# A change to a kernel

A Trainium2 kernel in raw Bass. Each change is traced through the code before it is run; then its result is given, and at the end why.

## The inputs

From the reference program:

~~~python
kernel_name = 'mk_lm_tower_d1_tok_ids768_r4_bd8a55'
~~~

The reference program's inputs, by name, type and shape:

~~~text
x: int32 [16, 128]
itok_BS_0_15: int32 [16, 128]
itok_BS_0_3: int32 [16, 128]
itok_BS_0_9999: int32 [16, 128]
itok_BS_0_2047: int32 [16, 128]
fside_BS_age_tau: float32 [16, 128]
fside_BS_delays_tau: float32 [16, 128]
L0_tok_word_table: float32 [8000, 192]
L0_tok_modalities_table: float32 [16, 192]
L0_tok_seg_table: float32 [4, 192]
L0_tok_npi_table: float32 [2500, 192]
L0_tok_posi_table: float32 [512, 192]
L0_tok_age_w: float32 [1, 191]
L0_tok_age_b: float32 [191]
L0_tok_age_w0: float32 [1, 1]
L0_tok_age_b0: float32 [1]
L0_tok_delay_w: float32 [1, 191]
L0_tok_delay_b: float32 [191]
L0_tok_delay_w0: float32 [1, 1]
L0_tok_delay_b0: float32 [1]
L0_tok_ln_gamma: float32 [192]
L0_tok_ln_beta: float32 [192]
L0_attn_qkv_w: float32 [576, 192]
L0_attn_qkv_b: float32 [576]
L0_attn_proj_w: float32 [192, 192]
L0_attn_proj_b: float32 [192]
L0_attn_q_norm_w: float32 [16]
L0_attn_k_norm_w: float32 [16]
L0_ffn_ln_w: float32 [192]
L0_ffn_w_router: float32 [192, 16]
L0_ffn_wi: float32 [16, 192, 768]
L0_ffn_wo: float32 [16, 768, 192]
~~~

## The kernel

This version passes the check below. Parts that the changes do not touch are left out, as marked.

~~~python
from contextlib import ExitStack
import concourse.bass as bass
from concourse import mybir
F32 = mybir.dt.float32
BF16 = mybir.dt.bfloat16
I32 = mybir.dt.int32
U32 = mybir.dt.uint32
ALU = mybir.AluOpType
ACT = mybir.ActivationFunctionType
AX = mybir.AxisListType.X
P = 128
NSEQ = 16
D = 192
HALF = D // 2
HEADS = 12
HD = D // HEADS
GROUPS = 3
CHUNKS = HEADS // GROUPS
HPAD = 32
NE = 16
CAP = 64
FF = 768
FC = FF // P
SLOTS = NSEQ * CAP
BT = P // 2
SPLIT = SLOTS // BT
NLISTS = NE * SPLIT
D2 = D - P
WI2 = FF // 2
WI_COLS = FF + WI2
WO_COLS = FC * D
WCOL = WI_COLS + WO_COLS
REST = (slice(D2, P), slice(0, D2))
REST_D = (slice(P, D), slice(0, D2))
GW = GROUPS * HPAD
MODAL_V, SEG_V, WORD_V, NPI_V, POS_V = 16, 4, 8000, 2500, 512
T2V = D - 1
NPAIR = NSEQ // 2
NBLK = NSEQ * P // BT + NE
NTILE = NBLK // 2
ROW = 2 * D + 1
BIG = float(1 << 20)
RSQRT_BITS = 1597463007.0
ROUND = 12582912.0
TWO_PI = 6.283185307179586
TWO_PI_HI = 6.28125
TWO_PI_LO = TWO_PI - TWO_PI_HI
# ... lines 48 to 56 stand in the diff
    with ctx:
        def sb(name, shape, dt=F32):
            return ctx.enter_context(nc.sbuf_tensor(name, shape, dt))
        sems = {}
        def sem(name):
            if name not in sems:
                sems[name] = ctx.enter_context(nc.semaphore("s_" + name))
            return sems[name]
        weights = sb("weights", [P, NE * WCOL])
        w_by_expert = weights[:, :].rearrange("p (e c) -> p e c", e=NE)
        shared = sb("shared", [P, SHARED])
        def carver(ap, start, end):
            at = [start]
            def carve(cols):
                a = at[0]
                at[0] += cols
# ... lines 73 to 90 stand in the diff
        pvT = [share_a(HEADS * HPAD) for _ in range(2)]
        nT = oT
# ... lines 93 to 100 stand in the diff
        o_sb = [share_a(D) for _ in range(2)]
        hid = share_b(FF)
        hidT = share_b(FC * P)
        res = [share_b(D) for _ in range(2)]
        gT = share_b(2 * P)
        grow = [share_b(ROW) for _ in range(4)]
        ident = sb("ident", [P, P])
        identb = sb("identb", [P, 3, P], BF16)
        guard16 = [sb(f"guard16{u}", [P, GW], BF16) for u in range(2)]
        guardT = [sb(f"guardT{u}", [GW, P], BF16) for u in range(2)]
        wrout = sb("wrout", [HALF, 2, NE])
        vectors = sb("vectors", [P, 7, D])
        t2v_w, t2v_b = vectors[:, 0:2, :], vectors[:, 2:4, :]
        gamma_bc, beta_bc, lnw_bc = (vectors[:, k, :] for k in (4, 5, 6))
        tau = sb("tau", [P, 2, NSEQ])
        ids = sb("ids", [P, NSEQ, 4], I32)
        pair_table = shared[0:MODAL_V * SEG_V, 0:2 * D]
        rawid = shared[:, 2 * D:2 * D + 5 * NSEQ].bitcast(I32).rearrange("p (k n) -> p k n", k=5)
        wrapped = shared[:, 2 * D + 5 * NSEQ:2 * D + 10 * NSEQ].rearrange("p (k n) -> p k n", k=5)
        qk_norm = sb("qk_norm", [GW, 2])
        qk_scale = sb("qk_scale", [GW, 1])
        mhalf = sb("mhalf", [P, 2])
        expert_iota = sb("expert_iota", [P, NE])
        token_iota = sb("token_iota", [P, NSEQ])
        pair_small = sb("small", [P, 2, 160])
        small = [pair_small[:, u, :] for u in range(2)]
        ms_qk = sb("ms_qk", [P, 2, 2 * HEADS])
        rs_qk = sb("rs_qk", [P, 2, 2 * HEADS])
        nr_qk = sb("nr_qk", [P, 2, 2 * HEADS])
        idx4 = [sb(f"idx4{u}", [P, 4], I32) for u in range(2)]
        slots = sb("slot_i", [P, 2], I32)
        slot_i = [slots[:, u:u + 1] for u in range(2)]
        tops = sb("top_i", [P, 2, 8], U32)
        top_i = [tops[:, u, :] for u in range(2)]
        onehot16 = [sb(f"onehot16{u}", [P, NE], BF16) for u in range(2)]
        total = sb("total", [P, NE])
        no_token = shared[:, 1152:1152 + P].bitcast(I32)
        tok_col = [sb(f"tok_col{u}", [P, 1], I32) for u in range(2)]
        list_edge = sb("list_edge", [P, SPLIT])
        plan = shared[:, 5888:6288]
        blk_idx = sb("blk_idx", [P, NTILE])
        blk_pen = sb("blk_pen", [P, NTILE])
        blk_col = sb("blk_col", [P, NTILE], I32)
        blk_entry = sb("blk_entry", [P, NTILE], I32)
        blk_token = sb("blk_token", [P, NTILE], I32)
        half_pos = sb("half_pos", [P, 1])
        low_half = sb("low_half", [P, 1])
        oidx = [sb(f"oidx{u}", [P, 1], I32) for u in range(2)]
        psum = [ctx.enter_context(nc.psum_tensor(f"psum{u}", [P, 4, 512], F32)) for u in range(2)]
        psum_s = [psum[u][:, 0:3, :] for u in range(2)]
        psum_m = [psum[u][:, 3, :] for u in range(2)]
        def cols(tile, start, n):
            return tile[:, start:start + n]
        def both(start):
            return pair_small[:, :, start]
        STATS, MV, RSTD1, MV2, RSTD2, MV3, RSTD3, SSQ, RSTDN = 0, 8, 10, 12, 14, 16, 18, 20, 22
        NMR1, NMR2, NMR3, STATS3, RSUM, TOP, NEGTOP, EXPS, ZSUM, ONEH, SCR = 24, 25, 26, 28, 72, 84, 92, 93, 109, 110, 126
        TOPF, PRIO, BASE, KEEP, DEST, SPLITNO = 144, 145, 146, 147, 148, 149
        pair_dram = nc.dram_tensor("pair_rows", [MODAL_V * SEG_V, D], F32).ap()
        rows = nc.dram_tensor("token_rows", [NSEQ * P, ROW], F32).ap()
        lists = nc.dram_tensor("expert_lists", [BT * NLISTS, 1], I32).ap()
        def freed(eng, semaphore, value):
            if not isinstance(value, int) or value > 0:
                eng.wait_ge(semaphore, value)
        def seqs(i):
            return [(u, 2 * i + u) for u in range(2)]
        def further(i):
            return not isinstance(i, int) or i + 3 < NPAIR
        def phase_a(start, eng, back, route):
            start()
            back(0, True, True, False)
            with eng.Fori(1, NPAIR - 3) as i:
                back(i, True, True, True)
            back(NPAIR - 3, True, True, True)
# ... lines 175 to 182 stand in the diff
        @block.sync
        def _(sp):
            def load(name, dst, src):
                sp.dma_start(dst, src).then_inc(sem(name), 16)
            load("raw_ids", rawid[:, :, :], t["ids"].rearrange("k p n -> p k n"))
            load("pair_parts", pair_table[:, 0:D], t["modal_table"].unsqueeze(1).broadcast_to([MODAL_V, SEG_V, D]))
            load("pair_parts", pair_table[:, D:2 * D], t["seg_table"].unsqueeze(0).broadcast_to([MODAL_V, SEG_V, D]))
            load("vectors", tau[:, :, :], t["taus"].rearrange("k p n -> p k n"))
            load("vectors", vectors[:, :, :], t["vectors"].partition_broadcast(P))
            sp.wait_ge(sem("pair_sum"), 1)
            load("pair_stored", pair_dram, pair_table[:, 0:D])
            load("const", wqkv[0:HALF, 0, :], t["qkv_wT"][0:HALF, :])
            load("const", wqkv[0:HALF + 1, 1, :], t["qkv_wT"][HALF:D + 1, :])
            load("const", wproj[0:HALF, 0, :], t["proj_wT"][0:HALF, :])
            load("const", wproj[0:HALF + 1, 1, :], t["proj_wT"][HALF:D + 1, :])
            load("const", wrout[:, :, :], t["w_router"].rearrange("(k p) f -> p k f", p=HALF))
# ... lines 199 to 244 stand in the diff
            sp.wait_ge(sem("scattered0"), 16 * (NTILE // 2))
            sp.wait_ge(sem("scattered1"), 16 * (NTILE // 2))
        @block.gpsimd
        def _(pool):
            turn = {name: pool.alloc_register("turn_" + name) for name in ("idx4", "rp", "dest")}
            for name, first in (("idx4", 9), ("rp", 1), ("dest", 1)):
                pool.reg_mov(turn[name], first)
            def arrived(name, value):
                if isinstance(value, int):
                    pool.wait_ge(sem(name), value)
                else:
                    pool.wait_ge(sem(name), turn[name])
                    pool.reg_add(turn[name], turn[name], 1)
            nc.gpsimd.memset(ident[:, :], 0.0).then_inc(sem("g"), 1)
            nc.gpsimd.memset(identb[:, :, :], 1.0).then_inc(sem("g"), 1)
            pool.wait_ge(sem("g"), 2)
            nc.gpsimd.affine_select(out=ident[:, :], in_=ident[:, :], compare_op=ALU.not_equal, fill=1.0,
                                    base=0, pattern=[[-1, P]], channel_multiplier=1).then_inc(sem("ident"), 1)
            nc.gpsimd.affine_select(out=identb[:, 2, :], in_=identb[:, 2, :], compare_op=ALU.is_equal, fill=0.0,
                                    base=0, pattern=[[-1, P]], channel_multiplier=1).then_inc(sem("ident"), 1)
            nc.gpsimd.affine_select(out=identb[:, 0, :], in_=identb[:, 0, :], compare_op=ALU.is_ge, fill=0.0,
                                    base=0, pattern=[[1, P]], channel_multiplier=-1).then_inc(sem("ident"), 1)
            nc.gpsimd.memset(mhalf[:, :], -0.5).then_inc(sem("g"), 1)
            nc.gpsimd.iota(expert_iota[:, :], [[1, NE]], base=0, channel_multiplier=0,
                           allow_small_or_imprecise_dtypes=True).then_inc(sem("ident"), 1)
            nc.gpsimd.iota(token_iota[:, :], [[P, NSEQ]], base=0, channel_multiplier=1,
                           allow_small_or_imprecise_dtypes=True).then_inc(sem("ident"), 1)
            nc.gpsimd.iota(list_edge[:, :], [[BT, SPLIT]], base=BT, channel_multiplier=0,
                           allow_small_or_imprecise_dtypes=True).then_inc(sem("ident"), 1)
            nc.gpsimd.iota(blk_idx[:, :], [[2, NTILE]], base=0, channel_multiplier=0,
                           allow_small_or_imprecise_dtypes=True).then_inc(sem("ident"), 1)
            G = nc.gpsimd
            def gather_tables(i, u):
                n = 2 * i + u
                freed(pool, sem("summed"), 2 * i)
                G.tensor_copy(idx4[u][:, :], ids[:, bass.ds(n, 1), :].rearrange("p a k -> p (a k)")).then_inc(sem("idx4"), 1)
                arrived("idx4", n + 1)
                for k, table in enumerate((t["word_table"], t["npi_table"], t["posi_table"], pair_dram)):
                    if k == 3 and isinstance(i, int) and n == 0:
                        pool.wait_ge(sem("pair_stored"), 16)
                    G.indirect_dma_start(
                        out=terms[u][:, k * D:(k + 1) * D], out_offset=None, in_=table,
                        in_offset=bass.IndirectOffsetOnAxis(ap=idx4[u][:, k:k + 1], axis=0),
                    ).then_inc(sem(f"gathered{u}"), 16)
            def power(i, src, made, done):
                pool.wait_ge(sem(made), i + 1)
                G.tensor_tensor(both(src[1]), both(src[0]), mhalf[:, :], ALU.pow).then_inc(sem(done), 1)
            def embed(i):
                power(i, (MV + 1, RSTD1), "var1", "rstd1")
            def scale_shift(i):
                for u, n in seqs(i):
                    h = h_all[:, bass.ds(n * D, D)]
                    pool.wait_ge(sem("ident"), 7)
                    pool.wait_ge(sem("ln1a"), n + 1)
                    G.tensor_tensor(h, h, gamma_bc, ALU.mult).then_inc(sem("ln1b"), 1)
                for u, n in seqs(i):
                    h = h_all[:, bass.ds(n * D, D)]
                    pool.wait_ge(sem("ident"), 7)
                    pool.wait_ge(sem("ln1b"), n + 1)
                    G.tensor_tensor(h, h, beta_bc, ALU.add).then_inc(sem("h"), 1)
            def unrouted(i, u):
                n = 2 * i + u
                arrived("rp", n + 1)
                G.tensor_scalar(x2[u], row[u][:, 0:D], row[u][:, 2 * D:2 * D + 1], None, ALU.mult).then_inc(sem("rp_n"), 1)
                pool.wait_ge(sem("rp_n"), n + 1)
                G.tensor_tensor(x2[u], x2[u], row[u][:, D:2 * D], ALU.add).then_inc(sem("out0"), 1)
            def enlist(i, u):
                if u == 0:
                    arrived("dest", i + 1)
                G.indirect_dma_start(
                    out=lists, out_offset=bass.IndirectOffsetOnAxis(ap=slot_i[u], axis=0),
                    in_=tok_col[u][:, :], in_offset=None, bounds_check=BT * NLISTS - 1, oob_is_err=False,
                ).then_inc(sem("listed"), 16)
            def start():
                for i in range(2):
                    for u in range(2):
                        gather_tables(i, u)
                    embed(i)
                    if i == 0:
                        pool.wait_ge(sem("vectors"), 32)
# ... lines 325 to 334 left out
            def back(i, with_front, with_tok, with_route):
# ... lines 336 to 351 left out
                for u, n in seqs(i):
                    pool.wait_ge(sem("x2"), n + 1)
                    G.tensor_tensor(row[u][:, D:2 * D], x2[u], h1[u], ALU.add).then_inc(sem("base"), 1)
# ... lines 355 to 358 left out
            pool.wait_ge(sem("listed"), 16 * NSEQ)
            def list_tile(q):
                pool.wait_ge(sem("blk_entry"), 1)
                G.indirect_dma_start(
                    out=blk_token[:, q:q + 1], out_offset=None, in_=lists,
                    in_offset=bass.IndirectOffsetOnAxis(ap=blk_entry[:, q:q + 1], axis=0),
                ).then_inc(sem(f"blk_token{q % 4}"), 16)
            def gather_rows(q):
                pool.wait_ge(sem(f"blk_token{q % 4}"), 16 * (q // 4 + 1))
                G.indirect_dma_start(
                    out=grow[q % 4], out_offset=None, in_=rows,
                    in_offset=bass.IndirectOffsetOnAxis(ap=blk_token[:, q:q + 1], axis=0),
                ).then_inc(sem(f"rows{q % 4}"), 16)
            def scatter(q):
                pool.wait_ge(sem("res"), q + 1)
                G.indirect_dma_start(
                    out=out, out_offset=bass.IndirectOffsetOnAxis(ap=oidx[q % 2][:, :], axis=0),
                    in_=res[q % 2], in_offset=None, bounds_check=NSEQ * P - 1, oob_is_err=False,
# ... lines 377 to 379 left out
            pool.wait_ge(sem("out_plain"), 32 * (NSEQ - 2))
# ... lines 381 to 394 left out
        def _(act):
# ... lines 396 to 398 left out
            def sines(i):
                for u, n in seqs(i):
                    r = turns[u].rearrange("p (k d) -> p k d", k=2)
                    a = terms[u][:, 4 * D:6 * D].rearrange("p (k d) -> p k d", k=2)
                    act.wait_ge(sem("reduced"), n + 1)
                    S.activation(a[:, :, 0:T2V], r[:, :, 0:T2V], ACT.Sin).then_inc(sem("sin"), 1)
            def ln1(i):
                for u, n in seqs(i):
                    h = h_all[:, bass.ds(n * D, D)]
                    act.wait_ge(sem("nmr1"), i + 1)
                    normalize(h, h, u, RSTD1, NMR1).then_inc(sem("ln1a"), 1)
            def attn_in(i):
                for u, n in seqs(i):
                    act.wait_ge(sem("nmr2"), i + 1)
                    freed(act, sem("p_xT"), 2 * i)
                    normalize(xn[u], h_all[:, bass.ds(n * D, D)], u, RSTD2, NMR2).then_inc(sem("xn"), 1)
# ... lines 415 to 422 left out
            def values(i, u):
# ... lines 424 to 426 left out
                S.copy(v_aug[u].rearrange("p (h d) -> p h d", d=HPAD)[:, :, 0:HD],
                       psum_s[u][:, 1, 0:D].rearrange("p (h d) -> p h d", d=HD)).then_inc(sem("v"), 1)
            def copy_pv(i, u):
                act.wait_ge(sem("p_pv"), 2 * i + u + 1)
                S.copy(pvT[u], psum_m[u][:, 0:HEADS * HPAD]).then_inc(sem("pvT"), 1)
# ... lines 432 to 443 left out
            def exp_logits(i):
                for u, n in seqs(i):
                    act.wait_ge(sem("negtop"), i + 1)
                    act.wait_ge(sem("topi"), n + 1)
                    S.activation(cols(small[u], EXPS, NE), psum_m[u][:, LG:LG + NE], ACT.Exp,
# ... lines 449 to 473 left out
            def back(i, with_front, with_tok, with_route):
# ... lines 475 to 505 left out
                for u, n in seqs(i):
                    act.wait_ge(sem("nmr3"), i + 1)
                    freed(act, sem("out_plain"), 64 * i)
                    normalize(x2[u], h1[u], u, RSTD3, NMR3).then_inc(sem("x2"), 1)
                for u, n in seqs(i):
                    act.wait_ge(sem("x2"), n + 1)
                    S.activation(o_sb[u], x2[u], ACT.Square, accum_out=cols(small[u], SSQ + 1, 1)).then_inc(sem("ssq"), 1)
# ... lines 513 to 515 left out
            hid_ps = psum[0][:, 0:2, 0:WI2]
            hidT_ps = psum[1][:, 0:2, :].rearrange("p b c -> p (b c)")[:, 0:FC * P]
# ... lines 518 to 526 left out
            for u, n in seqs(NPAIR - 1):
# ... lines 528 to 530 left out
                act.dma_start(rows[n * P:(n + 1) * P, :], row[u]).then_inc(sem("rows_last"), 16)
            for u, n in seqs(NPAIR - 1):
                act.wait_ge(sem("out0"), n + 1)
                act.dma_start(out[n * P:(n + 1) * P, :], x2[u]).then_inc(sem("out_last"), 16)
# ... lines 535 to 545 left out
        def _(dve):
# ... lines 547 to 549 left out
            for u in range(2):
                for tile in (xT[u], oT[u]):
                    V.memset(tile[HALF:HALF + 1, :], 1.0).then_inc(sem("ones"), 1)
                V.memset(v_aug[u].rearrange("p (h d) -> p h d", d=HPAD)[:, :, HD:HD + 1], 1.0).then_inc(sem("ones"), 1)
                V.memset(v_aug[u].rearrange("p (h d) -> p h d", d=HPAD)[:, :, HD + 1:HPAD], 0.0).then_inc(sem("ones"), 1)
# ... lines 555 to 557 left out
            tables = list(enumerate((WORD_V, NPI_V, POS_V, MODAL_V, SEG_V)))
            for k, rows in tables:
                V.tensor_scalar(wrapped[:, k, :], rawid[:, k, :], 0.0, float(rows), ALU.is_lt, ALU.mult).then_inc(sem("wrap"), 1)
            for k, rows in tables:
                dve.wait_ge(sem("wrap"), k + 1)
                V.tensor_tensor(wrapped[:, k, :], wrapped[:, k, :], rawid[:, k, :], ALU.add).then_inc(sem("wrap"), 1)
            for k, rows in tables:
                dve.wait_ge(sem("wrap"), len(tables) + k + 1)
                V.tensor_scalar(wrapped[:, k, :], wrapped[:, k, :], 0.0, float(rows - 1), ALU.max, ALU.min).then_inc(sem("wrap"), 1)
# ... lines 567 to 581 left out
            def reduce_args(i):
                a = [terms[u][:, 4 * D:6 * D].rearrange("p (k d) -> p k d", k=2) for u in range(2)]
                for u, n in seqs(i):
                    freed(dve, sem("summed"), 2 * i)
                    for k in range(2):
                        V.scalar_tensor_tensor(a[u][:, k, :], t2v_w[:, k, :], tau[:, k, bass.ds(n, 1)], t2v_b[:, k, :],
                                               ALU.mult, ALU.add).then_inc(sem("arg"), 1)
                r = [turns[u].rearrange("p (k d) -> p k d", k=2) for u in range(2)]
# ... lines 590 to 596 left out
            def reduce_args_on(i):
                a = [terms[u][:, 4 * D:6 * D].rearrange("p (k d) -> p k d", k=2) for u in range(2)]
                r = [turns[u].rearrange("p (k d) -> p k d", k=2) for u in range(2)]
# ... lines 600 to 627 left out
            def h_of(u, n):
                return h_all[:, bass.ds(n * D, D)]
            def sum_terms(i):
                for u, n in seqs(i):
                    dve.wait_ge(sem("sin"), n + 1)
                    dve.wait_ge(sem(f"gathered{u}"), 64 * (i + 1))
                    V.tensor_tensor(terms[u][:, 0:3 * D], terms[u][:, 0:3 * D], terms[u][:, 3 * D:6 * D], ALU.add).then_inc(sem("added0"), 1)
                for u, n in seqs(i):
                    dve.wait_ge(sem("added0"), n + 1)
                    V.tensor_tensor(terms[u][:, 0:D], terms[u][:, 0:D], terms[u][:, D:2 * D], ALU.add).then_inc(sem("added1"), 1)
                for u, n in seqs(i):
                    dve.wait_ge(sem("added1"), n + 1)
                    V.tensor_tensor(h_of(u, n), terms[u][:, 0:D], terms[u][:, 2 * D:3 * D], ALU.add).then_inc(sem("summed"), 1)
                variance(i, h_of, "summed", "var1", STATS, MV, LN_EPS, "1")
# ... lines 642 to 644 left out
            def head_norm(i):
# ... lines 646 to 661 left out
                for u, n in seqs(i):
                    V.tensor_tensor(qk_pad[u].rearrange("p (h d) -> p h d", d=HPAD)[:, :, 0:HD],
                                    psum_s[u][:, 0, 0:2 * D].rearrange("p (h d) -> p h d", d=HD),
                                    rs_qk[:, u, :].unsqueeze(2).broadcast_to([P, 2 * HEADS, HD]), ALU.mult).then_inc(sem("qk"), 1)
            def guard(i, u):
                dve.wait_ge(sem("p_guard"), 2 * i + u + 1)
                V.tensor_reduce(guard16[u][:, :].rearrange("p (g c) -> p g c", c=HPAD)[:, :, 0:CHUNKS],
                                psum_s[u].rearrange("p g (c m) -> p g c m", m=P), AX,
                                ALU.max).then_inc(sem("guard"), 1)
            def attended(i, u):
                n = 2 * i + u
                pv = psum_m[u][:, 0:HEADS * HPAD].rearrange("p (h d) -> p h d", d=HPAD)
                dve.wait_ge(sem("p_pvback"), n + 1)
                freed(dve, sem("ssq"), 2 * i)
                V.reciprocal(cols(small[u], RSUM, HEADS), pv[:, :, HD]).then_inc(sem("rsum"), 1)
                dve.wait_ge(sem("rsum"), n + 1)
                V.tensor_tensor(o_sb[u].rearrange("p (h d) -> p h d", d=HD), pv[:, :, 0:HD],
                                cols(small[u], RSUM, HEADS).unsqueeze(2).broadcast_to([P, HEADS, HD]),
# ... lines 680 to 686 left out
            def experts_in(i):
                dve.wait_ge(sem("ssq"), 2 * i + 2)
                V.tensor_scalar(both(SSQ), both(SSQ + 1), 1.0 / D, RMS_EPS, ALU.mult, ALU.add).then_inc(sem("ssq_e"), 1)
                for u, n in seqs(i):
                    dve.wait_ge(sem("rstdn"), i + 1)
                    freed(dve, sem("out_plain"), 64 * i)
                    V.scalar_tensor_tensor(row[u][:, 0:D], x2[u], cols(small[u], RSTDN, 1), lnw_bc,
                                           ALU.mult, ALU.mult).then_inc(sem("normed"), 1)
            def choose(i):
                for u, n in seqs(i):
# ... lines 697 to 701 left out
                    V.max(cols(small[u], TOP, 8), psum_m[u][:, LG:LG + NE]).then_inc(sem("top"), 1)
                dve.wait_ge(sem("top"), 2 * i + 2)
                V.tensor_scalar(both(NEGTOP), both(TOP), -1.0, None, ALU.mult).then_inc(sem("negtop"), 1)
                for u, n in seqs(i):
                    s = small[u]
                    V.max_index(top_i[u], cols(s, TOP, 8), psum_m[u][:, LG:LG + NE]).then_inc(sem("topi"), 1)
# ... lines 708 to 710 left out
                for u, n in seqs(i):
                    V.tensor_scalar(cols(small[u], ONEH, NE), expert_iota[:, :], cols(small[u], TOPF, 1), None, ALU.is_equal).then_inc(sem("oneh"), 1)
                for u, n in seqs(i):
                    dve.wait_ge(sem("oneh"), n + 1)
                    V.tensor_copy(onehot16[u][:, :], cols(small[u], ONEH, NE)).then_inc(sem("oneh16"), 1)
            def place(i):
                for u, n in seqs(i):
                    s = small[u]
                    dve.wait_ge(sem("zsum"), n + 1)
                    V.reciprocal(row[u][:, 2 * D:2 * D + 1], cols(s, ZSUM, 1)).then_inc(sem("rp"), 1)
                    freed(dve, sem("listed"), 32 * i)
                    V.tensor_copy(tok_col[u][:, :], token_iota[:, bass.ds(n, 1)]).then_inc(sem("tokcol"), 1)
                    dve.wait_ge(sem("p_prio"), n + 1)
                    V.scalar_tensor_tensor(cols(s, SCR, NE), psum_m[u][:, LG + NE:LG + 2 * NE], 1.0, cols(s, ONEH, NE), ALU.mult, ALU.mult,
                                           accum_out=cols(s, PRIO, 1)).then_inc(sem("prio"), 1)
                    dve.wait_ge(sem("total"), n + 1)
                    V.scalar_tensor_tensor(cols(s, EXPS, NE), total[:, :], 1.0, cols(s, ONEH, NE), ALU.mult, ALU.mult,
                                           accum_out=cols(s, BASE, 1)).then_inc(sem("basep"), 1)
                    V.scalar_tensor_tensor(total[:, :], psum_m[u][:, LG + 2 * NE:LG + 3 * NE], float(CAP), total[:, :],
# ... lines 730 to 749 left out
            def start():
                reduce_args(0)
                reduce_args_on(0)
                sum_terms(0)
                shift(0, MV, RSTD1, NMR1, "1")
                second_norm(0)
                reduce_args(1)
                reduce_args_on(1)
                dve.wait_ge(sem("const"), 16 * N_CONST)
                V.scalar_tensor_tensor(qk_scale[:, :], qk_norm[:, 0:1], HD ** -0.5, qk_norm[:, 1:2], ALU.mult, ALU.mult).then_inc(sem("qk_scale"), 1)
                dve.wait_ge(sem("zeros"), 2)
                head_norm(0)
                sum_terms(1)
                shift(1, MV, RSTD1, NMR1, "1")
                dve.wait_ge(sem("zeros"), 4)
                guard(0, 0)
                guard(0, 1)
                second_norm(1)
                reduce_args(2)
                reduce_args_on(2)
            def route(i):
                choose(i)
                place(i)
            def back(i, with_front, with_tok, with_route):
                if with_tok:
                    sum_terms(i + 2)
                if with_route:
                    choose(i - 1)
                if with_tok:
                    shift(i + 2, MV, RSTD1, NMR1, "1")
                if with_route:
                    place(i - 1)
                if with_front:
                    head_norm(i + 1)
                attended(i, 0)
                attended(i, 1)
                if further(i):
                    reduce_args(i + 3)
                if with_tok:
                    second_norm(i + 2)
                if with_front:
                    guard(i + 1, 0)
                residual(i)
                shift(i, MV3, RSTD3, NMR3, "3")
                if with_front:
                    guard(i + 1, 1)
                if further(i):
                    reduce_args_on(i + 3)
                experts_in(i)
            phase_a(start, dve, back, route)
            steps = [0]
            def planned(ins):
                steps[0] += 1
                ins.then_inc(sem("plan"), 1)
                dve.wait_ge(sem("plan"), steps[0])
            dve.wait_ge(sem("total"), NSEQ + 1)
            dve.wait_ge(sem("halves"), 3)
            big, big2 = (shared[:, 4608 + 512 * k:4608 + 512 * k + NTILE * NE].rearrange("p (j e) -> p j e", e=NE) for k in range(2))
            nb, cum, ones = (cols(plan, a, NE) for a in (16, 32, 48))
            nth, ej, before, within, length, late = (cols(plan, 112 + 32 * a, NTILE) for a in range(6))
            over_k = shared[:, 5632:5632 + NE * SPLIT].rearrange("p (e k) -> p e k", k=SPLIT)
            def over(v):
                return v.unsqueeze(1).broadcast_to([P, NTILE, NE])
            planned(V.memset(ones, 1.0))
            planned(V.scalar_tensor_tensor(over_k, total[:, :].unsqueeze(2).broadcast_to([P, NE, SPLIT]), BT + 0.5,
                                           list_edge[:, :].unsqueeze(1).broadcast_to([P, NE, SPLIT]), ALU.add, ALU.is_gt))
            planned(V.tensor_reduce(nb, over_k, AX, ALU.add))
            planned(V.tensor_tensor_scan(cum, ones, nb, 0.0, ALU.mult, ALU.add))
            planned(V.tensor_scalar(nth, blk_idx[:, :], 1.0, cum[:, NE - 1:NE], ALU.add, ALU.min))
            planned(V.tensor_tensor(big, over(cum), nth.unsqueeze(2).broadcast_to([P, NTILE, NE]), ALU.is_lt))
            planned(V.tensor_reduce(ej, big, AX, ALU.add))
            planned(V.tensor_scalar(blk_col[:, :], ej, float(WCOL), None, ALU.mult))
            planned(V.tensor_tensor(big2, big, over(nb), ALU.mult))
            planned(V.tensor_reduce(before, big2, AX, ALU.add))
            planned(V.scalar_tensor_tensor(within, nth, 1.0, before, ALU.subtract, ALU.subtract))
            planned(V.scalar_tensor_tensor(length, ej, float(SPLIT), within, ALU.mult, ALU.add))
            planned(V.tensor_scalar(late, half_pos[:, 0:1].broadcast_to([P, NTILE]), float(NLISTS), None, ALU.mult))
            V.tensor_tensor(blk_entry[:, :], length, late, ALU.add).then_inc(sem("blk_entry"), 1)
            def take_weights(q, part):
                lo, hi = ((0, WI_COLS), (WI_COLS, WCOL))[part]
# ... lines 830 to 836 stand in the diff
            def columns(q):
                return [dve.value_load(blk_col[k * BT:k * BT + 1, q:q + 1], min_val=0, max_val=(NE - 1) * WCOL) for k in range(2)]
            def result(q):
                dve.wait_ge(sem(f"blk_token{q % 4}"), 16 * (q // 4 + 1))
                if q >= 2:
                    dve.wait_ge(sem(f"scattered{q % 2}"), 16 * (q // 2))
                V.tensor_tensor(oidx[q % 2][:, :], blk_token[:, q:q + 1], blk_pen[:, q:q + 1], ALU.add).then_inc(sem("oidx"), 1)
                dve.wait_ge(sem("b_y"), q + 1)
                dve.wait_ge(sem("oidx"), q + 1)
                g = grow[q % 4]
# ... lines 847 to 853 stand in the diff
            planned(V.tensor_tensor(big2, big, over(total[:, :]), ALU.mult))
            planned(V.tensor_reduce(length, big2, AX, ALU.add))
            planned(V.tensor_scalar(within, within, float(BT), half_pos[:, 0:1], ALU.mult, ALU.add))
            planned(V.tensor_tensor(within, within, length, ALU.is_ge))
            planned(V.tensor_tensor(late, blk_idx[:, :], nth, ALU.is_ge))
            planned(V.tensor_tensor(within, within, late, ALU.add))
            planned(V.tensor_scalar(blk_pen[:, :], within, BIG, None, ALU.mult))
            take_weights(0, 1)
            for q in range(NTILE):
                if q + 1 < NTILE:
                    at = columns(q + 1)
                    take_weights(q + 1, 0)
                if q >= 1:
                    result(q - 1)
                if q + 1 < NTILE:
                    take_weights(q + 1, 1)
            result(NTILE - 1)
        @block.tensor
        def _(pe):
            T = nc.tensor
            def halves(dst, src, done):
                T.transpose(dst(0), src[:, 0:HALF], ident[:, :])
                T.transpose(dst(1), src[:, HALF:D], ident[:, :]).then_inc(sem(done), 1)
            def over_d(dst, xt, w, start, width, bias):
                k1 = HALF + 1 if bias else HALF
                T.matmul(dst, xt[0:HALF, 0:P], w[0:HALF, 0, start:start + width], start=True, stop=False)
                return T.matmul(dst, xt[0:k1, P:2 * P], w[0:k1, 1, start:start + width], start=False, stop=True)
            def k_pad(u):
                return qk_pad[u][:, HEADS * HPAD:]
            def turn_x(i, u):
                pe.wait_ge(sem("xn"), 2 * i + u + 1)
                freed(pe, sem("probs"), 2 * i + u - 1)
                halves(lambda k: psum_s[u][0:HALF, 2, k * P:(k + 1) * P], xn[u], "p_xT")
            def qkv(i, u):
                pe.wait_ge(sem("xT"), 2 * i + u + 1)
                over_d(psum_s[u][:, 0, 0:2 * D], xT[u], wqkv, 0, 2 * D, True)
                over_d(psum_s[u][:, 1, 0:D], xT[u], wqkv, 2 * D, D, True).then_inc(sem("p_qkv"), 1)
            def turn_qk(i, u):
                n = 2 * i + u
                pe.wait_ge(sem("qk"), n + 1)
                for c in range(CHUNKS):
                    last = T.transpose(psum_s[u][0:GW, 2, c * P:(c + 1) * P], k_pad(u)[:, c * GW:(c + 1) * GW], ident[:, :])
                last.then_inc(sem("p_kT"), 1)
                pe.wait_ge(sem("v"), n + 1)
                for c in range(CHUNKS):
                    last = T.transpose(psum_s[u][0:GW, 1, c * P:(c + 1) * P], qk_pad[u][:, c * GW:(c + 1) * GW], ident[:, :])
                last.then_inc(sem("p_qT0"), 1)
            def guard_scores(i, u):
                n = 2 * i + u
                pe.wait_ge(sem("kT"), n + 1)
                pe.wait_ge(sem("qT"), n + 1)
                for h in range(HEADS):
                    c, g = divmod(h, GROUPS)
                    rows_ = slice(g * HPAD, g * HPAD + HD)
                    last = T.matmul(psum_s[u][:, g, c * P:(c + 1) * P], qT[u][rows_, c * P:(c + 1) * P],
                                    kT[u][rows_, c * P:(c + 1) * P], start=True, stop=True)
                last.then_inc(sem("p_guard"), 1)
            def turn_guard(i, u):
                pe.wait_ge(sem("guard"), 2 * i + u + 1)
                freed(pe, sem("h1"), 2 * i + u - 1 if not isinstance(i, int) or i else 0)
                T.matmul(psum_m[u][0:GW, 2 * P:3 * P], guard16[u][:, :], identb[:, 2, :], start=True, stop=True).then_inc(sem("p_guardT"), 1)
            def scores_T(i, u):
                pe.wait_ge(sem("guard"), 2 * i + u + 1)
                for h in range(HEADS):
                    c, g = divmod(h, GROUPS)
                    rows_ = slice(g * HPAD, g * HPAD + HD)
                    T.matmul(psum_s[u][:, g, c * P:(c + 1) * P], kT[u][rows_, c * P:(c + 1) * P],
                             qT[u][rows_, c * P:(c + 1) * P], start=c == 0, stop=False)
            def subtract_guard(i, u):
                pe.wait_ge(sem("guardT"), 2 * i + u + 1)
                for h in range(HEADS):
                    c, g = divmod(h, GROUPS)
                    at, rows_ = g * HPAD + c, slice(g * HPAD, g * HPAD + CHUNKS)
                    last = T.matmul(psum_s[u][:, g, c * P:(c + 1) * P], identb[rows_, 2, at:at + 1].broadcast_to([CHUNKS, P]),
                                    guardT[u][rows_, :], start=False, stop=c == CHUNKS - 1)
                last.then_inc(sem("p_sT"), 1)
            def attend(i, u):
                pe.wait_ge(sem("probs"), 2 * i + u + 1)
                freed(pe, sem("total"), 2 * i + 1 if not isinstance(i, int) or i else 0)
                for h in range(HEADS):
                    c, g = divmod(h, P // HPAD)
                    at = (h % GROUPS * CHUNKS + h // GROUPS) * P
                    last = T.matmul(psum_m[u][g * HPAD:(g + 1) * HPAD, c * P:(c + 1) * P], v_aug[u][:, h * HPAD:(h + 1) * HPAD],
                                    probsT[u][:, at:at + P], start=True, stop=True)
                last.then_inc(sem("p_pv"), 1)
            def turn_pv(i, u):
                pe.wait_ge(sem("pvT"), 2 * i + u + 1)
                for c in range(HEADS * HPAD // P):
# ... lines 942 to 949 left out
            def turn_n(i, u):
                pe.wait_ge(sem("normed"), 2 * i + u + 1)
                halves(lambda k: psum_m[u][0:HALF, (2 + k) * P:(3 + k) * P], row[u], "p_nT")
            def logits(i, u):
                pe.wait_ge(sem("nT"), 2 * i + u + 1)
                over_d(psum_m[u][:, LG:LG + NE], nT[u], wrout, 0, NE, False).then_inc(sem("p_logit"), 1)
            def places(i, u):
# ... lines 957 to 959 left out
                T.matmul(psum_m[u][:, LG + NE:LG + 2 * NE], identb[:, 0, :], onehot16[u][:, :], start=True, stop=True)
                T.matmul(psum_m[u][:, LG + 2 * NE:LG + 3 * NE], identb[:, 1, :], onehot16[u][:, :], start=True, stop=True).then_inc(sem("p_prio"), 1)
# ... lines 962 to 1013 left out
            hid_ps = psum[0][:, 0:2, 0:WI2]
            hidT_ps = psum[1][:, 0:2, :].rearrange("p b c -> p (b c)")[:, 0:FC * P]
            def turn_rows(q):
                pe.wait_ge(sem(f"rows{q % 4}"), 16 * (q // 4 + 1))
                g, to = grow[q % 4], psum[0][:, 2, :]
                T.transpose(to[:, 0:P], g[:, 0:P], ident[:, :])
                T.transpose(to[:, P:2 * P], g[:, D2:D], ident[:, :]).then_inc(sem("b_gT"), 1)
            def hidden(q):
                pe.wait_ge(sem("gT"), q + 1)
                pe.wait_ge(sem("wi_now"), 2 * q + 2)
                for b in range(2):
                    for k in range(2):
                        T.matmul(hid_ps[k * BT:(k + 1) * BT, b, :], gT[:, b * P + k * BT:b * P + (k + 1) * BT],
                                 w_now[q % 2][k][:, b * WI2:(b + 1) * WI2], start=True, stop=False)
                for b in range(2):
                    for k in range(2):
                        at = (1 - b) * P + k * BT
                        last = T.matmul(hid_ps[k * BT:(k + 1) * BT, b, :], gT[REST[b], at:at + BT],
                                        w_now[q % 2][k][REST[b], FF:WI_COLS], start=False, stop=True)
                last.then_inc(sem("b_hid"), 1)
            def turn_hid(q):
                pe.wait_ge(sem("hid"), q + 1)
                for c in range(FC):
                    last = T.transpose(hidT_ps[:, c * P:(c + 1) * P], hid[:, c * P:(c + 1) * P], ident[:, :])
                last.then_inc(sem("b_hidT"), 1)
            def output(q):
# ... lines 1040 to 1042 left out
                for c in range(FC):
                    for k in range(2):
                        last = T.matmul(psum[q % 2][k * BT:(k + 1) * BT, 3, 0:D], hidT[:, c * P + k * BT:c * P + (k + 1) * BT],
                                        w_now[q % 2][k][:, WI_COLS + c * D:WI_COLS + (c + 1) * D], start=c == 0, stop=c == FC - 1)
# ... lines 1047 to 1056 left out
def kernel(**inputs):
# ... lines 1058 to 1063 left out
    qk_norm = np.zeros((GROUPS, HPAD, 2), a["L0_attn_q_norm_w"].dtype)
    qk_norm[:, :HD, 0] = a["L0_attn_q_norm_w"]
    qk_norm[:, :HD, 1] = a["L0_attn_k_norm_w"]
    arrays = {
# ... lines 1068 to 1081 left out
        "wi": a["L0_ffn_wi"],
        "wo": a["L0_ffn_wo"],
# ... lines 1084 to 1088 left out
    out = nc.dram_tensor("tower_out", [NSEQ * P, D], F32, kind="ExternalOutput").ap()
    tower_kernel(nc, t, out)
    r = run_bass_kernel_spmd(nc, [arrays], core_ids=[0])
    return r.results[0]["tower_out"].reshape(NSEQ, P, D)
~~~

## The check

Each version is built for the chip and then run in the instruction-level simulator with its race detector on. The run must end, and the outputs must be finite and agree with the reference within bounds. A version can fail by a data race, a semaphore race, a deadlock, NaN or inf, wrong values, a read of memory that it has not written, or a refusal by the build. The simulator fills memory that was never written with NaN and refuses most reads of bytes that still belong to an earlier tile. The race detector takes semaphore waits and drains, with what follows from them, as order. Queue order serves between TensorE's matmuls and transposes, except in the row-tile case below; on another engine it does not order a compute instruction's write after an earlier compute instruction's read, whatever the distance. It also counts as data races, when nothing orders them, two engines on one PSUM bank and 32-partition quadrant, reads included; two matmuls from different row tiles of one tiling mode into one bank and quadrant; and two Pool instructions in which different Q7 cores both read or both write the same 16 partitions, the cores being counted from each operand's start partition. A wait on an engine's compute instruction covers its earlier compute instructions. Most reads of SBUF or PSUM bytes last written under another tensor's name are refused, padding included.

## Change 1, to the kernel above

~~~diff
--- before.py
+++ after.py
@@ -48,9 +48,10 @@
 PI_BELOW = 3.1415925
 LN_EPS, NORM_EPS, RMS_EPS = 1e-12, 1e-5, 1e-6
 SHARED = 13188
-ARENA_FIRST = 9
-WCOL_SPARE = 3072
-ARENA_SPARE = 384
+ARENA_FIRST = 12
+WI_PARTS = 4
+WO_PARTS = 3
+PARTS = WI_PARTS + WO_PARTS
 def tower_kernel(nc, t, out):
     assert NBLK == 48 and NTILE == 24
     ctx = ExitStack()
@@ -73,18 +74,14 @@
                 assert at[0] <= end, (at[0], end)
                 return ap[:, a:a + cols]
             return carve
-        arena = carver(weights, ARENA_FIRST * WCOL + ARENA_SPARE, NE * WCOL)
+        arena = carver(weights, ARENA_FIRST * WCOL, NE * WCOL)
         share_a = carver(shared, 0, SHARED)
         share_b = carver(shared, 0, SHARED)
-        terms = [arena(6 * D) for _ in range(2)]
-        turns = [arena(2 * D) for _ in range(2)]
-        xn = [arena(D) for _ in range(2)]
         xT = [arena(2 * P) for _ in range(2)]
         squares = [arena(2 * D) for _ in range(2)]
         qk_pad = [arena(2 * HEADS * HPAD) for _ in range(2)]
         kT = [arena(CHUNKS * P) for _ in range(2)]
         qT = [arena(CHUNKS * P) for _ in range(2)]
-        arena(WCOL_SPARE)
         v_aug = [arena(HEADS * HPAD) for _ in range(2)]
         h_all = arena(NSEQ * D)
         oT = [arena(2 * P) for _ in range(2)]
@@ -93,8 +90,11 @@
         probsT = [share_a(HEADS * P) for _ in range(2)]
         wqkv = share_a(2 * 3 * D)[0:HALF + 1, :].rearrange("p (k f) -> p k f", k=2)
         wproj = share_a(2 * D)[0:HALF + 1, :].rearrange("p (k f) -> p k f", k=2)
+        terms = [share_a(6 * D) for _ in range(2)]
+        turns = [share_a(2 * D) for _ in range(2)]
+        xn = [share_a(D) for _ in range(2)]
         w_now = [[share_b(WCOL) for _ in range(2)] for _ in range(2)]
-        share_a(4 * WCOL - 4992 - HEADS * HPAD)
+        share_a(4 * WCOL - 4992 - HEADS * HPAD - 2 * 9 * D)
         row = [share_a(ROW) for _ in range(2)]
         h1 = [share_a(D) for _ in range(2)]
         x2 = [share_a(D) for _ in range(2)]
@@ -175,8 +175,8 @@
             back(NPAIR - 2, True, False, True)
             back(NPAIR - 1, False, False, True)
             route(NPAIR - 1)
-        EARLY = 3
-        assert ARENA_FIRST - EARLY == NPAIR - 2
+        BEHIND = ((3, 4), (5, 6), (7,), (8, 9), (10,), (11,))
+        assert [0, 1, 2] + [e for b in BEHIND for e in b] == list(range(ARENA_FIRST))
         N_CONST = 6
         LG = 0
         block = ctx.enter_context(nc.Block())
@@ -199,46 +199,51 @@
             load("const", qk_norm[:, :], t["qk_norm"])
             sp.wait_ge(sem("zeroed"), 1)
             load("lists0", lists.rearrange("(p q) o -> p (q o)", p=P), no_token)
-            def load_expert(e):
-                loaded = sem(f"weights{e}")
-                for b in range(2):
+            def load_part(e, k, done):
+                if k < WI_PARTS:
+                    b, rest = divmod(k, 2)
                     f = slice(b * WI2, (b + 1) * WI2)
-                    sp.dma_start(w_by_expert[:, e, f], t["wi"][e][b * D2:b * D2 + P, f]).then_inc(loaded, 16)
-                    sp.dma_start(w_by_expert[REST[b], e, FF:WI_COLS],
-                                 t["wi"][e][REST_D[b], f]).then_inc(loaded, 16)
-                sp.dma_start(w_by_expert[:, e, WI_COLS:WCOL].rearrange("p (k f) -> p k f", k=FC),
-                             t["wo"][e].rearrange("(k p) f -> p k f", p=P)).then_inc(loaded, 16)
-            def load_expert_at(e):
-                at = e * WCOL
-                for b in range(2):
-                    f = slice(b * WI2, (b + 1) * WI2)
-                    sp.dma_start(weights[:, bass.ds(at + b * WI2, WI2)],
-                                 t["wi"][bass.ds(e, 1), b * D2:b * D2 + P, f].rearrange("o p f -> p (o f)")).then_inc(sem("weights"), 16)
-                    sp.dma_start(weights[REST[b], bass.ds(at + FF, WI2)],
-                                 t["wi"][bass.ds(e, 1), REST_D[b], f].rearrange("o p f -> p (o f)")).then_inc(sem("weights"), 16)
-                sp.dma_start(weights[:, bass.ds(at + WI_COLS, WO_COLS)].rearrange("p (k f) -> p k f", k=FC),
-                             t["wo"][bass.ds(e, 1), :, :].rearrange("o (k p) f -> p (o k) f", p=P)).then_inc(sem("weights"), 16)
-            def store_and_load(i, experts):
+                    if rest:
+                        part = sp.dma_start(w_by_expert[REST[b], e, FF:WI_COLS], t["wi"][e][REST_D[b], f])
+                    else:
+                        part = sp.dma_start(w_by_expert[:, e, f], t["wi"][e][b * D2:b * D2 + P, f])
+                else:
+                    k -= WI_PARTS
+                    c = FC // WO_PARTS
+                    part = sp.dma_start(
+                        w_by_expert[:, e, WI_COLS + k * c * D:WI_COLS + (k + 1) * c * D].rearrange("p (k f) -> p k f", k=c),
+                        t["wo"][e][k * c * P:(k + 1) * c * P, :].rearrange("(k p) f -> p k f", p=P))
+                part.then_inc(sem(done), 16)
+            def load_early(e):
+                for k in range(PARTS):
+                    before = e * PARTS + k
+                    if before > 0:
+                        sp.wait_ge(sem("weights"), 16 * before)
+                    load_part(e, k, "weights")
+            def load_late(e):
+                for k in range(PARTS):
+                    if k >= 2:
+                        sp.wait_ge(sem(f"weights{e}"), 16 * (k - 1))
+                    load_part(e, k, f"weights{e}")
+            def store(i):
                 for u, n in seqs(i):
                     sp.wait_ge(sem("out0"), n + 1)
-                    sp.dma_start(out[bass.ds(n * P, P), :], x2[u]).then_inc(sem("out_plain"), 16)
-                    sp.dma_start(rows[bass.ds(n * P, P), :], row[u]).then_inc(sem("out_plain"), 16)
-                for e in experts:
-                    load_expert_at(e)
-            sp.wait_ge(sem("xn"), 2)
-            for e in range(EARLY):
-                load_expert_at(e)
-            with sp.Fori(0, ARENA_FIRST - EARLY) as i:
-                store_and_load(i, [i + EARLY])
-            sp.wait_ge(sem("summed"), NSEQ)
-            load_expert(ARENA_FIRST)
-            store_and_load(NPAIR - 2, [])
+                    sp.dma_start(out[n * P:(n + 1) * P, :], x2[u]).then_inc(sem("out_plain"), 16)
+                    sp.dma_start(rows[n * P:(n + 1) * P, :], row[u]).then_inc(sem("out_plain"), 16)
+            sp.wait_ge(sem("summed"), 2)
+            for e in range(3):
+                load_early(e)
+            for i in range(NPAIR - 2):
+                store(i)
+                for e in BEHIND[i]:
+                    load_early(e)
+            store(NPAIR - 2)
             sp.wait_ge(sem("p_sT"), NSEQ)
-            for e in range(ARENA_FIRST + 1, NE - 2):
-                load_expert(e)
+            load_late(12)
+            load_late(13)
             sp.wait_ge(sem("p_logit"), NSEQ)
-            load_expert(NE - 2)
-            load_expert(NE - 1)
+            load_late(14)
+            load_late(15)
             sp.wait_ge(sem("out_plain"), 32 * (NSEQ - 2))
             sp.wait_ge(sem("rows_last"), 32)
             sp.wait_ge(sem("out_last"), 32)
@@ -830,7 +835,7 @@
                 if q >= 2:
                     dve.wait_ge(sem(("b_hid", "b_y")[part]), q - 1)
                 for e in range(max(2 * q, ARENA_FIRST), min(2 * q + 2, NE)):
-                    dve.wait_ge(sem(f"weights{e}"), 80)
+                    dve.wait_ge(sem(f"weights{e}"), 16 * PARTS)
                 for k in range(2):
                     V.tensor_copy(w_now[q % 2][k][:, lo:hi], weights[:, bass.ds(at[k] + lo, hi - lo)]).then_inc(
                         sem(("wi_now", "wo_now")[part]), 1)
@@ -847,7 +852,7 @@
                 V.scalar_tensor_tensor(res[q % 2], psum[q % 2][:, 3, 0:D], g[:, 2 * D:2 * D + 1], g[:, D:2 * D],
                                        ALU.mult, ALU.add).then_inc(sem("res"), 1)
             dve.wait_ge(sem("blk_entry"), 1)
-            dve.wait_ge(sem("weights"), 80 * ARENA_FIRST)
+            dve.wait_ge(sem("weights"), 16 * PARTS * ARENA_FIRST)
             at = columns(0)
             take_weights(0, 0)
             planned(V.tensor_tensor(big, over(expert_iota[:, :]), ej.unsqueeze(2).broadcast_to([P, NTILE, NE]), ALU.is_equal))
~~~

### Trace

1. The hunks in order.
- Constants: ARENA_FIRST 9 to 12, both spares removed, WI_PARTS/WO_PARTS/PARTS = 4/3/7 added.
- Arena: starts at 12*WCOL in `weights`; `terms`, `turns`, `xn` and the spare leave it.
- Shared: those three are carved by `share_a` after `wproj`; the pad shrinks by 2*9*D.
- EARLY is replaced by BEHIND and an assert.
- SP block: `load_part`, `load_early`, `load_late`, `store`; stores unrolled; semaphores `weights`, `weights12` to `weights15`, `out_plain`.
- DVE: `take_weights` waits 16*PARTS on `weights{e}`; the early wait becomes 16*PARTS*ARENA_FIRST.

2. Does the arena fit? WCOL = 1152 + 1152 = 2304, so it runs from 27648 to 36864, 9216 columns. It holds xT 512, squares 768, qk_pad 1536, kT 1024, qT 1024, v_aug 768, h_all 3072, oT 512. The sum is 9216, exactly full; the assert `at[0] <= end` holds.

3. Does shared fit? pvT 768 + probsT 3072 + wqkv 1152 + wproj 384 = 5376. terms then take 5376 to 7680, turns to 8448, xn to 8832. The pad is 9216 - 4992 - 384 - 3456 = 384, ending at 9216 as before. `row` and later tiles keep their places, and no tensor grows.

4. Do the moved tiles collide with other users of `shared`? The staging views end at 544, `no_token` is 1152 to 1280, both below 5376. The plan (5888 to 6288), `big2` (5120 to 5504) and `over_k` (5632 to 5888) now lie on terms, and w_now covers 0 to 9216. Their writes follow `dve.wait_ge(sem("total"), NSEQ + 1)`. DVE's own `total` updates follow p_prio of sequence 15, and that PE instruction covers the earlier reads of xn. The Sin reads of terms and turns are behind `dve.wait_ge(sem("sin"), n + 1)`, the gathers behind `gathered{u}` at 64*(i+1), and the last terms reads precede `summed`, on which the h chain feeding the router rests. The name is still the tensor `shared`, so no cross-name read arises. This closes.

5. Do the early loads touch live data? Experts 0 to 11 end at 12*2304 = 27648, the arena's start. No printed tile sits below it, so the gate `summed` >= 2 only paces. BEHIND flattens to 3..11 with six entries, matching `range(NPAIR - 2)` = 0..5.

6. Do the late loads touch live data? Expert 12 covers 27648 to 29952 (xT, squares, part of qk_pad); 13 covers 29952 to 32256 (qk_pad, kT, part of qT). The gate is `p_sT` >= 16. The PE reads of xT, qk_pad, kT and qT by `qkv`, `turn_qk`, `guard_scores` and `scores_T` for both last sequences precede or are covered by the last `subtract_guard`. squares' users are left out; in the passing layout squares lay at 25088 to 25856, under experts 10 and 11, behind the same gate. Expert 14 starts in qT's tail, then v_aug and h_all; 15 has h_all and oT. These wait `p_logit` >= 16, after attention, the residual and `logits` of nT.

7. Are the new DMA shapes right? For k = 0..3, divmod(k, 2) gives b = 0,0,1,1 and rest 0,1,0,1, the four old wi pieces. For wo, c = 6 // 3 = 2: columns 1152 + 384k to 1152 + 384(k+1), rows 256k to 256(k+1). The three pieces cover 1152 columns and 768 rows. Each adds 16, seven per expert: 112 = 16*PARTS, and twelve experts give 1344, the DVE's two counts.

8. Does expert choice stay covered? Tile q uses experts up to 2q+1, since each list gives at least one block from `BT + 0.5`. q = 6 waits on 12 and 13, q = 7 on 14 and 15; the first wait covers 0 to 11. Closed.

9. Can SP block for ever? `store(i)` waits `out0` of its own pair, then the loads wait only for SP's already issued DMAs. First trip: before = 0 issues freely; before = 1 waits 16; last, before = 83 waits 1328. The producers of `out0` wait on `out_plain` of earlier pairs, already issued. No cycle.

10. Is each `load_early` wait met by one set of increments? When `before` parts have been issued, the wait asks for 16*before, the whole sum. No mixture can meet it short of all. Sound.

11. Is the same true of `load_late`? The lines are `if k >= 2: sp.wait_ge(sem(f"weights{e}"), 16 * (k - 1))` and `load_part(e, k, f"weights{e}")`. For expert 12:
- k = 0 and k = 1 issue with no wait; up to 32 is outstanding on `weights12`.
- k = 2 waits for 16, half of the sum. Part 0's increment, part 1's, or a mixture of their partial ones can meet it.
- k = 4 waits for 48 with four parts issued (64): parts 2 and 3 may both be in flight.
- k = 6 waits for 80 with six issued (96).

12. Does queue order decide which part meets it? Both are SP DMAs. The Trainium skill's DMA page says completion is not FIFO per issuing engine, and that two DMAs in flight sharing one semaphore let the later one's early increments fill the count. It asks for one semaphore per in-flight slot. So the wait for 16 does not mean part 0. It guards no memory reuse, since the parts write disjoint places and DVE waits for the full 112; values would survive. But the wait itself can be met by different increments, which the check names as a semaphore race.

13. Do other printed DMA waits share this form? `gathered{u}` waits whole groups of 64, with the next group held by `summed`; `out_plain` and `listed` wait for everything issued by then; `weights` waits 1344 in all. Only `load_late` waits below its issued sum with nothing to order the increments left out.

14. Memory layout, counts, shapes and progress close. The one fault is `load_late`'s two-deep window on a single semaphore, certain to be issued for expert 12 at k = 2, before any output ends. Whether the detector grants two SP DMAs an order is the remaining doubt. The forecast is a semaphore race on `weights12`.

Verdict before the run: it fails with a semaphore race (chance of passing: 21 in 100).

### Result

The version failed with a semaphore race.

~~~text
SemaphoreRace: SP (I-281) waits for semaphore $113 s_weights12 >= 16, which can be met by SP (I-278) (incremented it to 16) and also by SP (I-279) (incremented it to 32): on hardware the wait may pass after either.
~~~

## Trying a fix

Step 11 found it: I-281 is the wait for 16 on `s_weights12` at k = 2 of `load_late(12)`; I-278 and I-279 are parts 0 and 1, which bring it to 16 and 32. Each wait must ask for everything issued, as `load_early` does; experts 13 to 15 share the line.

~~~diff
--- before.py
+++ after.py
@@ -223,6 +223,6 @@
             def load_late(e):
                 for k in range(PARTS):
-                    if k >= 2:
-                        sp.wait_ge(sem(f"weights{e}"), 16 * (k - 1))
+                    if k >= 1:
+                        sp.wait_ge(sem(f"weights{e}"), 16 * k)
                     load_part(e, k, f"weights{e}")
             def store(i):
~~~

Before part k exactly k parts are issued on `weights{e}`, so a wait for 16 * k needs all of them; the last asks for 96, and the DVE's 112 stays the full sum. No semaphore or space is added, and SP waits only for DMAs already issued. The remaining risk is a fault that the race hid, such as a left-out user of `squares` or of the tiles moved under the plan; the traced orders speak against it. Chance of passing: 86 in 100.

The patched version passed the check.

The run confirms that waiting for `16 * k` removes the ambiguity for experts 12 to 15, with nothing hidden behind it that the check can find; the patched version was not run on a chip. The patch cures the fault but adds more order than needed: it gives up the overlap of two parts in flight within `load_late`. Two semaphores used in turn, with the DVE's `16 * PARTS` wait split between them, would keep it.

## Why change 1 failed

The rule comes from the check and from the Trainium skill's DMA page: DMAs from one issuing engine do not complete in order, so a count below the sum issued has one meaning only when each increment it leaves out is ordered after the wait or after the increments it counts. Here part 1's increment was ordered after neither.

On a chip no data would be harmed, by the code: the early wait only paces, the parts write disjoint places, and DVE waits for all of `16 * PARTS` = 112. That is not run. Before the change, `load_expert` had no wait between its parts, only DVE's full 80.

The trace in hindsight. The forecast was right. Step 11 decided it, and step 12 gave the rule. Three details are false. Step 4 says the plan, `big2` and `over_k` "now lie on terms": `big2` spans 5120 to 5504, of which 5120 to 5376 is `wproj`. Step 4 also speaks of "the Sin reads of terms and turns": in `S.activation(a[:, :, 0:T2V], r[:, :, 0:T2V], ACT.Sin)` the Sin reads `turns` and writes `terms`. Step 14 says "before any output ends": `store(6)` precedes `load_late(12)`, and its `out0` depends on `out_plain` reaching 384, so the stores of pairs 0 to 5 have ended. Steps 4, 6 and 13 rest partly on left-out lines; the patched version's pass bears out their conclusions under the check. The first result settles step 14's doubt: the detector grants the increments of these two SP DMAs on `weights12` no order.

To carry over. When a change keeps several DMAs in flight on one semaphore, check that each wait asks for everything issued on it so far, or that each increment it does not count is ordered after the wait or after the increments it counts. A window of two parts that nothing orders, kept by waits for less than the sum issued, needs two semaphores, and the consumer's counts must be split to match.
